# A change to a kernel

A Trainium2 kernel in raw Bass. Each change is traced through the code before it is run; then its result is given, and at the end why.

## The inputs

The reference program's inputs, by name, type and shape:

~~~text
L0_attn_X: float32 [4, 1024, 256]
L0_attn_Wq: float32 [256, 256]
L0_attn_Wk: float32 [256, 256]
L0_attn_Wv: float32 [256, 256]
L0_attn_Wo: float32 [256, 256]
L0_ffn_SU_ug: float32 [256]
L0_ffn_SU_dp: float32 [1024]
L0_ffn_Wscale_ug: float32 [2048]
L0_ffn_Wscale_dp: float32 [256]
L0_ffn_W_up: float32 [1024, 256]
L0_ffn_W_gate: float32 [1024, 256]
L0_ffn_W_down: float32 [256, 1024]
~~~

## The kernel

This version passes the check below. Parts that the changes do not touch are left out, as marked.

~~~python
import concourse.bass as bass
from concourse import mybir
from contextlib import ExitStack
F32 = mybir.dt.float32
F32R = mybir.dt.float32r
BF16 = mybir.dt.bfloat16
ALU = mybir.AluOpType
ACT = mybir.ActivationFunctionType
AX = mybir.AxisListType
P = 128
B, T, D, H, DH = (4, 1024, 256, 16, 16)
INTER = 1024
SCALE = DH ** (-0.5)
EPS = 1e-05
CH = 512
NTOK = B * T
NCHUNK = NTOK // CH
QC = T // CH
TPC = CH // P
DC = D // P
IB = INTER // P
TB = T // P
HG = 4
NG = H // HG
NU = B * NG
NPAIR = HG // 2
SLOT = 64
ROWS = 3 * DH
VW = 2 * DH
HALF = DH // 2
NEG = -1e+30
TILES = []
for i in range(TB):
    for part in range(i // TPC + 1):
        w = min(P * (i + 1) - CH * part, CH)
        TILES += [(i, part, w, (0, 1))] if 2 * w <= CH else [(i, part, w, (0,)), (i, part, w, (1,))]
NT = len(TILES)
# ... lines 38 to 44 stand in the diff
        sem = lambda name: ctx.enter_context(nc.semaphore(name))
        self.ident = sb('ident', [P, P])
        self.one_hot = sb('one_hot', [P, 2 * P], BF16)
# ... lines 48 to 59 stand in the diff
        self.mt_ok = sem('mt_ok')
        self.shift_ok = sem('shift_ok')
def load_qk(eng, scr, q, k, v, done):
    b, g = divmod(v, NG)
    for which, dst in ((0, q), (1, k)):
        for e in range(2):
            src = scr['qk'][which, b, HG * g + e:HG * g + e + 3:2]
# ... lines 67 to 81 stand in the diff
    masked = part == i // TPC
    for n, p in enumerate(pairs):
        for e in range(2):
            if n == 0:
                wait_bank(e)
            rows = slice(SLOT * e, SLOT * e + ROWS)
            last = pe.matmul(ps[:, banks[e], n * w:(n + 1) * w], q[rows, p, i * P:(i + 1) * P],
                             k[rows, p, part * CH:part * CH + w], start=True, stop=not masked)
            if not masked and p == pairs[-1]:
                last.then_inc(done, 1)
        for late in range(2 * masked):
            for e in range(2):
                rows = slice(SLOT * e, SLOT * (e + 1))
                at = SLOT * (1 + e - late)
                end = (n + 1) * w
                last = pe.matmul(ps[:, banks[e], end - P + SLOT * late:end], sh.one_hot[rows, at:at + P],
                                 sh.mask[rows, at + SLOT * late:at + P], start=False, stop=late == 1)
                if late and p == pairs[-1]:
                    last.then_inc(done, 1)
def projection_block(nc, ps, io, scr, sh):
    x_d = io['x'].rearrange('(c t p) d -> c p t d', t=TPC, p=P)
    ctx = ExitStack()
    with ctx:
        sb = lambda name, shape, dt=F32: ctx.enter_context(nc.sbuf_tensor(name, shape, dt))
        sem = lambda name: ctx.enter_context(nc.semaphore(name))
# ... lines 107 to 133 left out
        def variances(dve, c):
            dve.wait_ge(x_in[c % 2], 16 * (c // 2 + 1))
            for t in range(TPC):
                last = dve.bn_stats(stats[:, t, :], x_sb[:, c % 2, t, :])
            last.then_inc(stats_ok, 1)
            dve.wait_ge(stats_ok, c + 1)
            for t in range(TPC):
                last = dve.bn_aggr(moments[:, t, :], stats[:, t, :])
            last.then_inc(moments_ok, 1)
# ... lines 143 to 147 left out
        def normalise(eng, c):
# ... lines 149 to 151 left out
            for t in range(TPC):
                last = eng.tensor_scalar(xn[:, t, :], x_sb[:, c % 2, t, :], moments[:, t, 0:1], rstd[:, t:t + 1],
                                         ALU.subtract, ALU.mult)
            last.then_inc(xn_ok, 1)
        def transposes(pe, c, d, bank):
            pe.wait_ge(xn_ok, c + 1)
            for t in range(TPC):
                last = pe.transpose(ps[:, bank, t * P:(t + 1) * P], xn[:, t, d * P:(d + 1) * P], ident[:, :])
            if d == DC - 1:
                last.then_inc(xt_ok, 1)
        def take_xh(act, c, bank):
            act.wait_ge(xt_ok, c + 1)
            act.copy(xh[c % 2][:, :, :], ps[:, bank:bank + 2, :]).then_inc(xh_ok, 1)
# ... lines 165 to 186 left out
        with raw:
            prep_weights(nc, ps, io, rsb, sh, had, table, scales, su_ug, su_dp, wqkv_hi, wqkv_lo, wug_hi, wug_lo,
                         wd_hi, wd_lo, minus_half, first_chunk)
        NHB = 4
        silu = sb('silu', [P, 2, CH])
        hid = sb('hid', [P, 2, CH])
        hid_hi = sb('hid_hi', [P, NHB, CH], F32R)
# ... lines 194 to 200 stand in the diff
        hh_ok, hl_ok = (sem('hh_ok'), sem('hl_ok'))
# ... lines 202 to 208 stand in the diff
        et_ok, et_read = (sem('early_tile_ok'), sem('early_tile_read'))
        NW = 24
        G_AT = (0, 4, 7, 11, 15, 17, 19, 21)
        U_AT = (1, 5, 8, 12, 16, 18, 20, 22)
        Q_AT, K_AT, V_AT, X_AT = ((2, 3), (9, 10), (6, 23), (13, 14))
        DOWN_AFTER = {8: 0, 10: 1, 12: 2, 16: 3, 18: 4, 20: 5}
        bank_of = lambda n: n % 4
        D_BANK, M_BANK = (4, 6)
        uses = []
        for n, v in enumerate(EARLY_UNITS):
            for k in range(NT):
                uses.append(('tile', v, k))
                if k == 1 and n:
                    uses.append(('rows', EARLY_UNITS[n - 1], 1))
# ... lines 223 to 232 stand in the diff
        @block.sync
        def _(eng):
            load_x(eng, 1)
            def store_kinds(c, which):
                eng.wait_ge(kind_hi_ok, 2 * c + which + 1)
                eng.wait_ge(kind_lo_ok, 2 * c + which + 1)
                b, half = divmod(c, QC)
                images = ((0, 0), (0, 1), (0, 0), (0, 1), (1, 0), (1, 1)) if which == 0 else (
                    (0, 0), (0, 1), (1, 0), (1, 1), (0, 0), (0, 1))
                for n, (low, odd) in enumerate(images):
                    dst = scr['qk'][which, b, :, n * HALF:(n + 1) * HALF, half * CH:(half + 1) * CH]
                    eng.dma_start(dst, kinds[which][:, 2 * low + odd, :].bitcast(F32)).then_inc(qk_out[which], 16)
# ... lines 245 to 252 stand in the diff
            def load_early(v):
                par = v % 2
                if v == EARLY_UNITS[0]:
                    eng.wait_ge(sh.ones_set, 1)
                if turn_of(v) < 2:
                    for which in range(2):
                        eng.wait_ge(qk_out[which], 2 * 6 * 16)
                else:
                    eng.wait_ge(et_ok, 2 * (tile_turn(EARLY_UNITS[turn_of(v) - 2], NT - 1) + 1))
                load_qk(eng, scr, sh.q_s[par], sh.k_s[par], v, sh.qs_in[par])
            for c in range(NCHUNK):
                if c + 2 < NCHUNK:
# ... lines 265 to 271 left out
                if c == 1:
                    load_early(EARLY_UNITS[0])
                    load_early(EARLY_UNITS[1])
                store_v(c, 1)
                if c == 1:
                    for n in range(2):
                        eng.wait_ge(v_out[n], 16 * 2)
                    load_v(eng, scr, sh, 0)
                    load_v(eng, scr, sh, 1)
                if c == 3:
                    load_early(EARLY_UNITS[2])
# ... lines 283 to 306 stand in the diff
                pool.tensor_tensor(hid_lo[:, ib % NHB, :], hid[:, ib % 2, :], hid_hi[:, ib % NHB, :].bitcast(F32),
                                   op=ALU.subtract).then_inc(hl_ok, 1)
            def rotate(c, which):
                pool.wait_ge(turned, 2 * c + which + 1)
                pool.tensor_tensor(rot[:, 0, 0, :], rot[:, 0, 0, :], rot[:, 0, 1, :], op=ALU.subtract)
                pool.tensor_tensor(rot[:, 1, 0, :], rot[:, 1, 0, :], rot[:, 1, 1, :], op=ALU.add).then_inc(rot_ok, 1)
            def kinds_low(c, which):
                pool.wait_ge(kind_hi_ok, 2 * c + which + 1)
                pool.wait_ge(rot_ok, 2 * c + which + 1)
                pool.tensor_tensor(kinds[which][:, 2:4, :], rot[:, :, 0, :], kinds[which][:, 0:2, :].bitcast(F32),
                                   op=ALU.subtract).then_inc(kind_lo_ok, 1)
            for c in range(NCHUNK):
# ... lines 319 to 321 left out
                if c + 1 < NCHUNK:
# ... lines 323 to 325 left out
                hidden_low(c, 2)
                rotate(c, 1)
                hidden_low(c, 3)
# ... lines 329 to 334 stand in the diff
                b, m = divmod(NW * c + n - 4, NW)
                if b == NCHUNK - 1 and m in X_AT:
                    m -= 4
# ... lines 338 to 347 left out
                elif m in V_AT:
                    pe.wait_ge(v_taken, 2 * b + V_AT.index(m) + 1)
                else:
                    pe.wait_ge(xl_ok, b + 2)
            def features(c, n, hi, lo, cols):
                par = c % 2
                wait_bank(c, n)
                terms = [(w, a, d) for d in range(DC) for w, a in ((hi, xh[par]), (hi, xl[par]), (lo, xh[par]))]
                for m, (w, a, d) in enumerate(terms):
                    last = pe.matmul(ps[:, bank_of(n), :], w[:, d, cols], a[:, d, :], start=m == 0,
                                     stop=m == len(terms) - 1)
                return last
            def values(c, n, nth):
                par = c % 2
                wait_bank(c, n)
                for t in range(2):
# ... lines 364 to 366 left out
                    for m, (a, w, d) in enumerate(terms):
                        last = pe.matmul(ps[:, bank_of(n), t * D:(t + 1) * D], a[:, d, tok], w[:, d, 2 * D:],
                                         start=m == 0, stop=m == len(terms) - 1)
                last.then_inc(v_ok, 1)
            def down(c, ib):
# ... lines 372 to 377 left out
                for o in range(DC):
                    cols = slice(o * P, (o + 1) * P)
                    for k, (w, h) in enumerate(((wd_hi, hid_hi), (wd_hi, hid_lo), (wd_lo, hid_hi))):
                        last = pe.matmul(ps[:, D_BANK + o, :], w[:, ib, cols], h[:, r, :],
                                         start=ib == 0 and k == 0, stop=ib == IB - 1 and k == 2)
                last.then_inc(down_ok, 1)
            def early(n):
                kind, v, k = uses[n]
                def bank_free(e):
                    if n and e == 0 and uses[n - 1][0] == 'tile':
                        pe.wait_ge(et_read, tile_turn(*uses[n - 1][1:]) + 1)
                    elif n and e == 0:
                        pe.wait_ge(sh.shift_ok, QC * turn_of(uses[n - 1][1]) + uses[n - 1][2] + 1)
                if kind == 'tile':
                    pe.wait_ge(sh.qs_in[v % 2], 64 * (turn_of(v) // 2 + 1))
# ... lines 393 to 402 left out
            for c in range(NCHUNK):
                pe.wait_ge(xh_ok, c + 1)
                pe.wait_ge(xl_ok, c + 1)
                for n in range(NW):
# ... lines 407 to 412 left out
                    elif n in Q_AT + K_AT:
                        at = (Q_AT + K_AT).index(n) * P
                        last = features(c, n, wqkv_hi, wqkv_lo, slice(at, at + P))
                        if n in (Q_AT[1], K_AT[1]):
                            last.then_inc(qk_ok, 1)
                    elif n in V_AT:
                        values(c, n, V_AT.index(n))
                    elif c + 1 < NCHUNK:
                        wait_bank(c, n)
                        transposes(pe, c + 1, X_AT.index(n), bank_of(n))
# ... lines 423 to 428 left out
                    for use in use_at.get((c, n), ()):
                        early(use)
            down(NCHUNK - 1, IB - 2)
# ... lines 432 to 438 stand in the diff
                if n >= 2:
                    act.wait_ge(hid_ok, n - 1)
                act.activation(silu[:, ib % 2, :], ps[:, bank_of(G_AT[ib]), :], ACT.Silu,
                               scale=ws_ug[:, IB + ib:IB + ib + 1]).then_inc(silu_ok, 1)
            def hidden_high(c, ib):
# ... lines 444 to 446 left out
                    act.wait_ge(down_ok, n - NHB + 1)
                act.copy(hid_hi[:, ib % NHB, :], hid[:, ib % 2, :]).then_inc(hh_ok, 1)
            def take_v(c, n):
# ... lines 450 to 457 stand in the diff
                    act.wait_ge(qk_out[which], 16 * 6 * c)
                act.copy(kinds[which][:, 0:2, :], rot[:, :, 0, :]).then_inc(kind_hi_ok, 1)
            def outer_gate(c):
# ... lines 461 to 463 left out
                for o in range(DC):
                    last = act.activation(y_sb[:, o, :], ps[:, D_BANK + o, :], ACT.Silu, scale=ws_dp[:, o:o + 1])
                last.then_inc(y_ok, 1)
            def early(n):
                kind, v, c = uses[n]
                if kind == 'rows':
                    act.wait_ge(sh.mt_ok, QC * turn_of(v) + c + 1)
                    act.mul(sh.shift[:, v % 4, c, :], ps[0:TPC * HG, M_BANK, 0:P], -1.0).then_inc(sh.shift_ok, 1)
            for c in range(NCHUNK):
                for n in range(NW):
# ... lines 474 to 491 left out
        def _(dve):
            def hidden(c, ib):
# ... lines 494 to 499 left out
                dve.scalar_tensor_tensor(hid[:, ib % 2, :], ps[:, bank_of(U_AT[ib]), :], ws_ug[:, ib:ib + 1],
                                         silu[:, ib % 2, :], ALU.mult, ALU.mult).then_inc(hid_ok, 1)
            def turn(c, which):
                bank = bank_of((Q_AT, K_AT)[which][0])
                pos = slice(c % QC * CH, (c % QC + 1) * CH)
                dve.wait_ge(qk_ok, 2 * c + which + 1)
                if 2 * c + which:
                    dve.wait_ge(kind_lo_ok, 2 * c + which)
                dve.tensor_tensor(rot[:, 0], ps[:, bank:bank + 2, :], table[:, 0:2, pos], op=ALU.mult)
                dve.tensor_tensor(rot[:, 1], ps[:, bank:bank + 2, :], table[:, 1:3, pos], op=ALU.mult).then_inc(turned, 1)
            def early(n):
# ... lines 511 to 516 left out
                if k == 0 and turn_of(v) >= 2:
                    dve.wait_ge(sh.mt_ok, QC * (turn_of(v) - 2) + 1)
# ... lines 519 to 522 left out
                if k == NT - 1:
                    dve.wait_ge(et_read, tile_turn(v, k) + 1)
                    if turn_of(v) >= 2:
                        dve.wait_ge(sh.mt_ok, QC * (turn_of(v) - 1))
# ... lines 527 to 542 left out
def prep_weights(nc, ps, io, sb, sh, had, table, scales, su_ug, su_dp, wqkv_hi, wqkv_lo, wug_hi, wug_lo, wd_hi, wd_lo,
                 minus_half, first_chunk):
    ctx = ExitStack()
    with ctx:
        sem = lambda name: ctx.enter_context(nc.semaphore(name))
# ... lines 548 to 570 left out
        def _(eng):
            eng.dma_start(had[:, :], io['had']).then_inc(small_in, 16)
            eng.dma_start(scales[:, :], io['scales']).then_inc(small_in, 16)
            src = io['wug'].rearrange('(c p) n -> p c n', p=P)
            for i in range(PARTS):
                cols = slice(i * PART, (i + 1) * PART)
                eng.dma_start(wug[:, :, cols], src[:, :, cols]).then_inc(ug_in[i], 16)
# ... lines 578 to 582 left out
        def _(act):
            act.dma_start(wd[:, 0], io['wd'].rearrange('(c p) n -> p c n', p=P)).then_inc(d_in, 16)
            act.wait_ge(scale_ok, 2)
            for n in range(NUG + ND):
                if n == NUG:
                    act.wait_ge(qkv_in, 16)
                    act.copy(wqkv_hi[:, :, :], wqkv[:, :, :]).then_inc(wq_hi, 1)
# ... lines 590 to 592 left out
                if n < NUG:
                    o, cols = (UG[n][0], slice(UG[n][1] * CH, (UG[n][1] + 1) * CH))
                    last = act.mul(wug_hi[:, o, cols], bank, su_ug_s[:, o:o + 1])
                else:
                    for k in range(CH // D):
                        ib = (n - NUG) * (CH // D) + k
                        last = act.mul(wd_hi[:, ib, :], bank[:, k * D:(k + 1) * D], su_dp_s[:, ib:ib + 1])
                last.then_inc(hi_ok, 1)
        @block.gpsimd
        def _(eng):
# ... lines 603 to 608 left out
            for stage in range(3):
# ... lines 610 to 612 left out
                src, dst = (wd[:, i].rearrange('p (a two b) n -> p a two b n', two=2, b=step) for i in (stage % 2, 1 - stage % 2))
                for o, op in ((0, ALU.add), (1, ALU.subtract)):
                    last = eng.tensor_tensor(dst[:, :, o], src[:, :, 0], src[:, :, 1], op=op)
                last.then_inc(d_fold, 1)
                if stage == 1:
                    first_chunk('rsqrt', eng)
# ... lines 619 to 624 stand in the diff
            eng.affine_select(out=sh.mask[:, :], in_=sh.mask[:, :], compare_op=ALU.is_ge, fill=NEG, base=SLOT,
                              pattern=[[-1, 2 * P]], channel_multiplier=1)
            eng.affine_select(out=sh.one_hot[:, :], in_=sh.one_hot[:, :], compare_op=ALU.not_equal, fill=1.0, base=SLOT,
                              pattern=[[-1, 2 * P]], channel_multiplier=1)
        @block.tensor
        def _(pe):
            pe.wait_ge(small_in, 16 * 2)
            for n in range(NUG + ND):
# ... lines 633 to 645 left out
                pe.matmul(ps[:, n % BANKS, :], had[:, :], rhs, start=True, stop=True).then_inc(prod, 1)
        @block.vector
        def _(dve):
# ... lines 649 to 656 left out
            for n in range(NUG + ND):
# ... lines 658 to 665 left out
                if n < NUG:
                    o, cols = (UG[n][0], slice(UG[n][1] * CH, (UG[n][1] + 1) * CH))
                    last = dve.scalar_tensor_tensor(wug_lo[:, o, cols], bank, su_ug_s[:, o:o + 1],
                                                    wug_hi[:, o, cols].bitcast(F32), ALU.mult, ALU.subtract)
                else:
                    for k in range(CH // D):
                        ib = (n - NUG) * (CH // D) + k
                        last = dve.scalar_tensor_tensor(wd_lo[:, ib, :], bank[:, k * D:(k + 1) * D], su_dp_s[:, ib:ib + 1],
                                                        wd_hi[:, ib, :].bitcast(F32), ALU.mult, ALU.subtract)
                last.then_inc(lo_ok, 1)
def attention_block(nc, ps, io, scr, sh):
    out_d = io['out'].rearrange('(o p) (c n) -> c o p n', p=P, n=CH)
    xt_d = io['xt'].rearrange('(o p) (c n) -> c p o n', p=P, n=CH)
    STEPS = [(c, j) for c in range(QC) for j in range(TPC * (c + 1))]
    NS = len(STEPS)
    NSTEP = NS * NU
    LAG = 2
    RING = 3
    first = lambda c, j: max(0, P * j - CH * c)
    diagonal = lambda c, j: P * j >= CH * c
    NDIAG = sum(diagonal(*s) for s in STEPS)
    SUMS = CH * HG * NG // P
    LATE = [(v, k) for v in range(NEARLY, NU) for k in range(NT)]
    START, SPAN = (3, 172)
    tile_step = lambda v, k: START + (NT * (v - NEARLY) + k) * SPAN // len(LATE)
    tiles_at, rows_at = ({}, {})
    for v, k in LATE:
        tiles_at.setdefault(tile_step(v, k), []).append((v, k))
# ... lines 694 to 704 stand in the diff
            chains.setdefault((start + later, what), ch)
    at = lambda g, what: chains.get((g, what))
    WORK = (5, 6, 7)
    S_BANK, PV_BANK = (0, 4)
    order = []
    for g in range(NSTEP):
        tiles = [('tile', v, k, e) for v, k in tiles_of(g) for e in range(2)]
        order += tiles[:4]
        if g in rows_at:
            order.append(('rows',) + rows_at[g])
        order += [('piece', at(g, ('piece', o)), o) for o in range(DC) if at(g, ('piece', o)) is not None]
        order += tiles[4:]
    done_in_steps = {use[1:] for use in order if use[0] == 'piece'}
    order += [('piece', ch, o) for ch in range(NCHUNK) for o in range(DC) if (ch, o) not in done_in_steps]
    turn_bank = {use: WORK[n % len(WORK)] for n, use in enumerate(order)}
    turn_before = {use: order[n - len(WORK)] for n, use in enumerate(order) if n >= len(WORK)}
    ctx = ExitStack()
# ... lines 722 to 738 stand in the diff
        gate_in = sb('gate_in', [P, 2, DC, CH])
# ... lines 740 to 754 stand in the diff
        block = ctx.enter_context(nc.Block())
        def wait_heads(eng, u, c):
            b, g = divmod(u, NG)
# ... lines 758 to 767 stand in the diff
                eng.dma_start(scr['heads'][QC * b + c, g], o_raw[c][:, :]).then_inc(o_out[c][b % 2], 16)
            def load_heads(ch):
# ... lines 770 to 783 stand in the diff
                eng.dma_start(gate_in[:, ch % 2], scr['gate'][ch].rearrange('o p n -> p o n')).then_inc(more_in[ch % 2], 16)
# ... lines 785 to 822 stand in the diff
                    keep_inverse(at(g, 'keep'))
                if at(g, 'spread') is not None:
                    spread_inverse(at(g, 'spread'))
# ... lines 826 to 834 stand in the diff
                for o in range(DC):
                    store_out(ch, o)
            for o in range(DC):
                eng.wait_ge(res_out[o], 16 * NCHUNK)
        @block.gpsimd
        def _(pool):
            def cut_ahead(u, s):
                for p in range(NPAIR):
                    pool.wait_ge(exp_ok, NPAIR * (NS * u + s) + p + 1)
                    v = probs[:, s % RING, p, :, 0:P]
# ... lines 845 to 856 stand in the diff
                    pool.wait_ge(piece_ok, DC * ch)
                pool.tensor_tensor(o_lo[:, :, :], o_n[:, :, :], o_hi[:, :, :].bitcast(F32), op=ALU.subtract).then_inc(low, 1)
# ... lines 859 to 863 left out
                pool.tensor_tensor(res[:, o, :], gated[:, o, :], xt_in[:, ch % 2, o, :], op=ALU.add).then_inc(res_ok, 1)
            for g in range(NSTEP):
# ... lines 866 to 871 stand in the diff
                    low_part(at(g, 'low'))
                for o in range(DC):
                    if at(g, ('sum', o)) is not None:
                        add_x(at(g, ('sum', o)), o)
            for ch in (NCHUNK - 2, NCHUNK - 1):
# ... lines 877 to 881 left out
        def _(pe):
            def wait_turn(use):
                if use not in turn_before:
                    return
                prev = turn_before[use]
                if prev[0] == 'tile':
                    pe.wait_ge(tile_read, 2 * (NT * (prev[1] - NEARLY) + prev[2]) + prev[3] + 1)
                elif prev[0] == 'rows':
                    pe.wait_ge(sh.shift_ok, QC * prev[1] + prev[2] + 1)
# ... lines 891 to 899 stand in the diff
                if c == 0:
                    pe.wait_ge(tile_read, 2 * (NT * (v - NEARLY) + LOW_TILES))
# ... lines 902 to 904 left out
                pe.transpose(ps[0:TPC * HG, turn_bank[use], 0:P], m.rearrange('p h t -> p (h t)'),
                             sh.ident[:, :]).then_inc(sh.mt_ok, 1)
            def scores(u, s, p):
                c, j = STEPS[s]
                par = u % 2
# ... lines 910 to 922 stand in the diff
                pe.wait_ge(exp_ok, NPAIR * (NS * u + s + 1))
# ... lines 924 to 935 stand in the diff
            def piece(ch, o):
                use = ('piece', ch, o)
                wait_turn(use)
                pe.wait_ge(wo_ok, 1)
                pe.wait_ge(high, ch + 1)
                pe.wait_ge(low, ch + 1)
                cols = slice(o * P, (o + 1) * P)
                terms = [(w, a, d) for d in range(DC) for w, a in ((wo_hi, o_hi), (wo_lo, o_hi), (wo_hi, o_lo))]
                for n, (w, a, d) in enumerate(terms):
                    last = pe.matmul(ps[:, turn_bank[use], :], w[:, d, cols], a[:, d, :], start=n == 0,
                                     stop=n == len(terms) - 1)
                last.then_inc(piece_ok, 1)
            for g in range(NSTEP):
                u, s = divmod(g, NS)
                tiles = tiles_of(g)
# ... lines 951 to 971 left out
        def _(act):
            def take_shift(v, c):
                act.wait_ge(sh.mt_ok, QC * v + c + 1)
                act.wait_ge(sh.row_in[c][v % 2], 64 * ((v - 4) // 2 + 1))
                act.mul(sh.shift[:, v % 4, c, :], ps[0:TPC * HG, turn_bank['rows', v, c], 0:P], -1.0).then_inc(sh.shift_ok, 1)
            def exponentials(u, s, p):
                c, j = STEPS[s]
                w = CH - first(c, j)
                act.wait_ge(scored, NPAIR * (NS * u + s) + p + 1)
                if NS * u + s >= RING:
                    act.wait_ge(pv_ok, NS * u + s - RING + 1)
                bank = S_BANK + 2 * p
                act.activation(probs[:, s % RING, p, :, 0:w], ps[:, bank:bank + 2, 0:w], ACT.Exp, scale=SCALE).then_inc(exp_ok, 1)
            def take_heads(u, c):
                act.wait_ge(pv_ok, NS * u + (TPC if c == 0 else NS))
                if u:
                    wait_heads(act, u - 1, c)
                act.copy(o_raw[c][:, :], ps[:, PV_BANK, :]).then_inc(o_taken, 1)
            def high_part(ch):
                act.wait_ge(scaled, ch + 1)
                if ch:
                    act.wait_ge(piece_ok, DC * ch)
                act.copy(o_hi[:, :, :], o_n[:, :, :]).then_inc(high, 1)
            for g in range(NSTEP):
# ... lines 996 to 1002 stand in the diff
                    take_shift(*rows_at[g])
                if s == TPC + 1:
# ... lines 1005 to 1007 left out
                if at(g, 'high') is not None:
                    high_part(at(g, 'high'))
            take_heads(NU - 1, 1)
            for ch in (NCHUNK - 2, NCHUNK - 1):
                high_part(ch)
        @block.vector
        def _(dve):
            def read_tile(v, k):
                i, part, w, pairs = TILES[k]
                n = len(pairs)
                nth = NT * (v - NEARLY) + k
                if k == 0:
                    dve.wait_ge(sh.mt_ok, QC * (v - 2) + 1)
                for e in range(2):
                    dve.wait_ge(tile_ok, 2 * nth + e + 1)
                    out = sh.mx[:, v % 2, 0 if i < TPC else 1 + part, 2 * e + pairs[0]:2 * e + pairs[-1] + 1, i % TPC]
                    dve.tensor_reduce(out, ps[:, turn_bank['tile', v, k, e], 0:n * w].rearrange('p (x k) -> p x k', x=n),
                                      axis=AX.X, op=ALU.max).then_inc(tile_read, 1)
                if k == NT - 1:
                    dve.wait_ge(tile_read, 2 * (nth + 1))
                    dve.wait_ge(sh.mt_ok, QC * (v - 1))
# ... lines 1029 to 1038 stand in the diff
                if ch:
                    dve.wait_ge(res_ok, DC * (ch - 1) + o + 1)
                dve.tensor_tensor(gated[:, o, :], ps[:, turn_bank['piece', ch, o], :], gate_in[:, ch % 2, o, :],
                                  op=ALU.mult).then_inc(gated_ok, 1)
            for g in range(NSTEP):
                u, s = divmod(g, NS)
                for v, k in tiles_of(g)[:2]:
                    read_tile(v, k)
                for o in range(DC):
                    if at(g, ('piece', o)) is not None:
# ... lines 1049 to 1068 stand in the diff
    }
    with nc.psum_tensor('ps', [P, 8, CH], F32) as ps:
        with ExitStack() as ctx:
            sh = Shared(nc, ctx)
            projection_block(nc, ps, io, scr, sh)
            attention_block(nc, ps, io, scr, sh)
def kernel(L0_attn_X, L0_attn_Wq, L0_attn_Wk, L0_attn_Wv, L0_attn_Wo, L0_ffn_SU_ug, L0_ffn_SU_dp, L0_ffn_Wscale_ug,
# ... lines 1076 to 1080 left out
    columns = lambda v: lay(np.asarray(v).reshape(-1, P).T)
# ... lines 1082 to 1085 left out
    theta = np.float32(10000.0) ** (np.float32(-2.0) * np.arange(DH // 2, dtype=np.float32) / np.float32(DH))
    angles = np.arange(T, dtype=np.float32)[:, None] * theta[None, :].astype(np.float32)
    cos, sin = (np.tile(f(angles).astype(np.float32).T, (H, 1)) for f in (np.cos, np.sin))
# ... lines 1089 to 1102 left out
    io = {n: nc.dram_tensor('in_' + n, a.shape, mybir.dt.from_np(a.dtype), kind='ExternalInput').ap()
          for n, a in arrays.items()}
    io['out'] = nc.dram_tensor('out_t', (D, NTOK), F32, kind='ExternalOutput').ap()
# ... lines 1106 to 1108 left out
~~~

## The check

Each version is built for the chip and then run in the instruction-level simulator with its race detector on. The run must end, and the outputs must be finite and agree with the reference within bounds. A version can fail by a data race, a semaphore race, a deadlock, NaN or inf, wrong values, a read of memory that it has not written, or a refusal by the build. The simulator fills memory that was never written with NaN and refuses most reads of bytes that still belong to an earlier tile.

## Change 1, to the kernel above

~~~diff
--- before.py
+++ after.py
@@ -38,7 +38,9 @@
 LOW_TILES = sum(i < TPC for i, _, _, _ in TILES)
 EARLY_UNITS = (2, 3, 0, 1)
 NEARLY = len(EARLY_UNITS)
+NBUF = 5
 turn_of = lambda v: EARLY_UNITS.index(v) if v < NEARLY else v
+loads_to = lambda v: v // NBUF + (2 if v % NBUF < 2 else 1)
 class Shared:
     def __init__(self, nc, ctx):
         sb = lambda name, shape, dt=F32: ctx.enter_context(nc.sbuf_tensor(name, shape, dt))
@@ -48,12 +50,14 @@
         self.mask = sb('mask', [P, 2 * P], BF16)
         self.q_s = [sb(f'q_s{i}', [P, NPAIR, T], F32R) for i in range(2)]
         self.k_s = [sb(f'k_s{i}', [P, NPAIR, T], F32R) for i in range(2)]
-        self.v_ones = [sb(f'v_ones{i}', [P, TB, HG * VW]) for i in range(2)]
+        self.v_raw = [sb(f'v_raw{i}', [P, TB, HG * DH]) for i in range(2)]
+        self.v_ones = [sb(f'v_ones{i}', [P, TB, HG, VW]) for i in range(2)]
         self.shift = sb('shift', [HG * TPC, 4, QC, P], F32R)
         self.mx = sb('mx', [P, 2, 3, HG, TPC])
         self.mx_high = sb('mx_high', [P, 2, HG, TPC])
         self.ones_set = sem('ones_set')
-        self.qs_in = [sem(f'qs_in{i}') for i in range(2)]
+        self.qs_in = [sem(f'qs_in{i}') for i in range(NBUF)]
+        self.v_set = sem('v_set')
         self.v_in = [sem(f'v_in{i}') for i in range(2)]
         self.row_in = [[sem(f'row_in{c}{i}') for i in range(2)] for c in range(QC)]
         self.high_ok = sem('high_ok')
@@ -67,15 +71,19 @@
             eng.dma_start(dst[SLOT * e:SLOT * e + ROWS, :, :].bitcast(F32), src.rearrange('x r t -> r x t')).then_inc(done, 16)
 def load_v(eng, scr, sh, v):
     b, g = divmod(v, NG)
-    eng.dma_start(sh.v_ones[v % 2][:, :, :], scr['v'][b, :, :, g * HG * VW:(g + 1) * HG * VW]).then_inc(sh.v_in[v % 2], 16)
-def load_rows(eng, sh, v, c):
+    eng.dma_start(sh.v_raw[v % 2][:, :, :], scr['v'][b, g]).then_inc(sh.v_in[v % 2], 16)
+def take_values(pool, sh, v):
+    pool.wait_ge(sh.v_in[v % 2], 16 * (v // 2 + 1))
+    pool.tensor_copy(sh.v_ones[v % 2][:, :, :, 0:DH],
+                     sh.v_raw[v % 2][:, :, :].rearrange('p t (h d) -> p t h d', d=DH)).then_inc(sh.v_set, 1)
+def load_rows(eng, sh, q_s, v, c):
     eng.wait_ge(sh.shift_ok, QC * turn_of(v) + c + 1)
     for e in range(2):
         row = SLOT * e + ROWS
         for p in range(NPAIR):
             h = NPAIR * e + p
             src = sh.shift[TPC * h:TPC * (h + 1), v % 4, c, :]
-            dst = sh.q_s[v % 2][row:row + 1, p, c * CH:(c + 1) * CH]
+            dst = q_s[v % NBUF][row:row + 1, p, c * CH:(c + 1) * CH]
             eng.dma_start(dst.bitcast(F32), src.bitcast(F32)).then_inc(sh.row_in[c][v % 2], 16)
 def score_tile(pe, ps, sh, banks, q, k, tile, wait_bank, done):
     i, part, w, pairs = tile
@@ -194,7 +202,7 @@
         hid_lo = sb('hid_lo', [P, NHB, CH], F32R)
         rot = sb('rot', [P, 2, 2, CH])
         kinds = [sb(f'kinds{i}', [P, 4, CH], F32R) for i in range(2)]
-        v_st = sb('v_st', [P, 2, 2, H, VW])
+        v_st = sb('v_st', [P, 2, NG, 2, HG * DH])
         y_sb = sb('y_sb', [P, DC, CH])
         gate_ok, up_ok = (sem('gate_ok'), sem('up_ok'))
         silu_ok, hid_ok = (sem('silu_ok'), sem('hid_ok'))
@@ -202,7 +210,7 @@
         down_ok, y_ok = (sem('down_ok'), sem('y_ok'))
         qk_ok, turned = (sem('qk_ok'), sem('turned'))
         rot_ok, kind_hi_ok, kind_lo_ok = (sem('rot_ok'), sem('kind_hi_ok'), sem('kind_lo_ok'))
-        v_ok, v_taken, v_ones_set = (sem('v_ok'), sem('v_taken'), sem('v_ones_set'))
+        v_ok, v_taken = (sem('v_ok'), sem('v_taken'))
         qk_out = [sem(f'qk_out{i}') for i in range(2)]
         v_out = [sem(f'v_out{i}') for i in range(2)]
         y_out = sem('y_out')
@@ -223,10 +231,10 @@
                 if k == LOW_TILES + 1:
                     uses.append(('rows', v, 0))
         uses.append(('rows', EARLY_UNITS[-1], 1))
-        SPAN = NW * (NCHUNK - 2) - 4
+        START, SPAN = (5, NW * (NCHUNK - 2) - 9)
         use_at = {}
         for n in range(len(uses)):
-            slot = n * SPAN // len(uses)
+            slot = START + n * SPAN // len(uses)
             use_at.setdefault((2 + slot // NW, slot % NW), []).append(n)
         tile_turn = lambda v, k: NT * turn_of(v) + k
         block = ctx.enter_context(nc.Block())
@@ -245,8 +253,9 @@
             def store_v(c, n):
                 eng.wait_ge(v_taken, 2 * c + n + 1)
                 b, half = divmod(c, QC)
-                dst = scr['v'][b, :, TPC * half + 2 * n:TPC * half + 2 * n + 2, :]
-                eng.dma_start(dst, v_st[:, n].rearrange('p t h d -> p t (h d)')).then_inc(v_out[n], 16)
+                dst = scr['v'][b, :, :, TPC * half + 2 * n:TPC * half + 2 * n + 2, :]
+                eng.dma_start(dst.rearrange('g p t n -> p g (t n)'),
+                              v_st[:, n].rearrange('p g t n -> p g (t n)')).then_inc(v_out[n], 16)
             def store_gate(c):
                 eng.wait_ge(y_ok, c + 1)
                 eng.dma_start(scr['gate'][c].rearrange('o p n -> p o n'), y_sb[:, :, :]).then_inc(y_out, 16)
@@ -283,24 +292,18 @@
                 if c == 5:
                     load_early(EARLY_UNITS[3])
                 if c == NCHUNK - 2:
-                    load_rows(eng, sh, EARLY_UNITS[2], 0)
+                    load_rows(eng, sh, sh.q_s, 0, 0)
+            load_rows(eng, sh, sh.q_s, 0, 1)
             store_gate(NCHUNK - 1)
-            load_rows(eng, sh, EARLY_UNITS[2], 1)
-            for half in range(QC):
-                load_rows(eng, sh, EARLY_UNITS[3], half)
             for which in range(2):
                 eng.wait_ge(qk_out[which], 16 * 6 * NCHUNK)
                 eng.wait_ge(v_out[which], 16 * NCHUNK)
                 eng.wait_ge(sh.v_in[which], 16)
                 eng.wait_ge(sh.qs_in[which], 2 * 64)
-                for half in range(QC):
-                    eng.wait_ge(sh.row_in[half][which], 64)
+                eng.wait_ge(sh.row_in[which][0], 64)
             eng.wait_ge(y_out, 16 * NCHUNK)
         @block.gpsimd
         def _(pool):
-            for n in range(2):
-                last = pool.memset(v_st[:, n, :, :, DH:], 1.0)
-            last.then_inc(v_ones_set, 1)
             def hidden_low(c, ib):
                 n = IB * c + ib
                 pool.wait_ge(hh_ok, n + 1)
@@ -329,6 +332,9 @@
                 kinds_low(c, 1)
                 for ib in range(4, IB):
                     hidden_low(c, ib)
+                if c == 3:
+                    take_values(pool, sh, 0)
+                    take_values(pool, sh, 1)
         @block.tensor
         def _(pe):
             def wait_bank(c, n):
@@ -432,7 +438,6 @@
             down(NCHUNK - 1, IB - 1)
         @block.scalar
         def _(act):
-            act.wait_ge(v_ones_set, 1)
             def gate_silu(c, ib):
                 n = IB * c + ib
                 act.wait_ge(gate_ok, n + 1)
@@ -450,8 +455,8 @@
                 act.wait_ge(v_ok, 2 * c + n + 1)
                 if c:
                     act.wait_ge(v_out[n], 16 * c)
-                act.copy(v_st[:, n, :, :, 0:DH], ps[:, bank_of(V_AT[n]), :].rearrange(
-                    'p (t h d) -> p t h d', t=2, d=DH)).then_inc(v_taken, 1)
+                act.copy(v_st[:, n], ps[:, bank_of(V_AT[n]), :].rearrange(
+                    'p (t g n) -> p g t n', t=2, g=NG)).then_inc(v_taken, 1)
             def kinds_high(c, which):
                 act.wait_ge(rot_ok, 2 * c + which + 1)
                 if c:
@@ -619,6 +624,7 @@
             eng.memset(sh.mask[:, :], 0.0)
             eng.memset(sh.one_hot[:, :], 0.0).then_inc(zero_ok, 1)
             for i in range(2):
+                eng.memset(sh.v_ones[i][:, :, :, :], 1.0)
                 last = eng.memset(sh.k_s[i][:, :, :].bitcast(F32), 1.0)
             last.then_inc(sh.ones_set, 1)
             eng.wait_ge(zero_ok, 1)
@@ -694,11 +700,10 @@
         if k in (LOW_TILES - 1, NT - 1):
             rows_at[tile_step(v, k) + 1] = (v, int(k == NT - 1))
     tiles_of = lambda g: tiles_at.get(g, [])
-    chain_at = {NS * (NG * (b + 1) + c): QC * b + c for b in range(B - 1) for c in range(QC)}
-    chain_at[NS * (NU - 1) + 5] = QC * (B - 1)
-    CHAIN = {'load': 3, 'recip': 5, 'keep': 6, 'spread': 8, 'scale': 11, 'high': 12, 'low': 13,
-             ('piece', 0): 15, ('piece', 1): 18, ('sum', 0): 16, ('sum', 1): 19,
-             ('out', 0): 17, ('out', 1): 20}
+    chain_at = {NS * (NG * (b + 1) + 2 * c): QC * b + c for b in range(B - 1) for c in range(QC)}
+    chain_at[NS * (NU - 1) + 4] = QC * (B - 1)
+    CHAIN = {'load': 4, 'recip': 10, 'keep': 11, 'spread': 15, 'scale': 21, 'high': 23, 'low': 23,
+             ('piece', 0): 26, ('piece', 1): 30, ('sum', 0): 28, ('sum', 1): 32, ('out', 0): 30, ('out', 1): 34}
     chains = {}
     for start, ch in chain_at.items():
         for what, later in CHAIN.items():
@@ -722,17 +727,17 @@
     with ctx:
         sb = lambda name, shape, dt=F32: ctx.enter_context(nc.sbuf_tensor(name, shape, dt))
         sem = lambda name: ctx.enter_context(nc.semaphore(name))
-        q_m = [sb(f'q_m{i}', [P, NPAIR, T], F32R) for i in range(2)]
-        k_m = [sb(f'k_m{i}', [P, NPAIR, T], F32R) for i in range(2)]
+        q_s = sh.q_s + [sb(f'q_s{i}', [P, NPAIR, T], F32R) for i in range(2, NBUF)]
+        k_s = sh.k_s + [sb(f'k_s{i}', [P, NPAIR, T], F32R) for i in range(2, NBUF)]
         probs = sb('probs', [P, RING, NPAIR, 2, CH])
         o_raw = [sb(f'o_raw{c}', [P, CH]) for c in range(QC)]
         wo = sb('wo_raw', [P, DC, D])
         wo_hi = sb('wo_hi', [P, DC, D], F32R)
         wo_lo = sb('wo_lo', [P, DC, D], F32R)
-        sums = sb('sums', [P, SUMS])
-        inverse = sb('inverse', [P, SUMS])
-        spread = sb('spread', [P, DC, CH])
-        o_in = sb('o_in', [P, DC, CH])
+        sums = sb('sums', [P, 2, SUMS])
+        inverse = sb('inverse', [P, 2, SUMS])
+        spread = sb('spread', [P, 2, DC, CH])
+        o_in = sb('o_in', [P, 2, DC, CH])
         o_n = sb('o_n', [P, DC, CH])
         o_hi = sb('o_hi', [P, DC, CH], F32R)
         o_lo = sb('o_lo', [P, DC, CH], F32R)
@@ -740,15 +745,16 @@
         xt_in = sb('xt_in', [P, 2, DC, CH])
         gated = sb('gated', [P, DC, CH])
         res = sb('res', [P, DC, CH])
-        qm_in = [sem(f'qm_in{i}') for i in range(2)]
+        ones_in = sem('ones_in')
         tile_ok, tile_read = (sem('tile_ok'), sem('tile_read'))
         scored, exp_ok, cut = (sem('scored'), sem('exp_ok'), sem('cut'))
         pv_ok, o_taken = (sem('pv_ok'), sem('o_taken'))
         o_out = [[sem(f'o_out{c}{i}') for i in range(2)] for c in range(QC)]
         wo_in, wo_hi_ok, wo_ok = (sem('wo_in'), sem('wo_hi_ok'), sem('wo_ok'))
-        sums_in, heads_in, spread_in = (sem('sums_in'), sem('heads_in'), sem('spread_in'))
+        sums_in, heads_in, spread_in = ([sem(f'{name}{i}') for i in range(2)] for name in ('sums_in', 'heads_in', 'spread_in'))
         more_in = [sem(f'more_in{i}') for i in range(2)]
-        inv_ok, inv_out = (sem('inv_ok'), sem('inv_out'))
+        inv_ok = sem('inv_ok')
+        inv_out = [sem(f'inv_out{i}') for i in range(2)]
         scaled, high, low = (sem('scaled'), sem('o_high'), sem('o_low'))
         piece_ok, gated_ok, res_ok = (sem('piece_ok'), sem('gated_ok'), sem('res_ok'))
         res_out = [sem(f'res_out{o}') for o in range(DC)]
@@ -758,10 +764,10 @@
             eng.wait_ge(o_out[c][b % 2], 16 * (NG * (b // 2) + g + 1))
         @block.sync
         def _(eng):
-            def load_max(v):
-                if v >= NEARLY + 2:
-                    eng.wait_ge(tile_ok, 2 * NT * (v - NEARLY - 1))
-                load_qk(eng, scr, q_m[v % 2], k_m[v % 2], v, qm_in[v % 2])
+            def load_unit(v):
+                if v >= NBUF:
+                    eng.wait_ge(scored, NPAIR * NS * (v - NBUF + 1))
+                load_qk(eng, scr, q_s[v % NBUF], k_s[v % NBUF], v, sh.qs_in[v % NBUF])
             def store_heads(u, c):
                 b, g = divmod(u, NG)
                 eng.wait_ge(o_taken, QC * u + c + 1)
@@ -770,14 +776,14 @@
                 b, c = divmod(ch, QC)
                 wait_heads(eng, NG * b + NG - 1, c)
                 heads = scr['heads'][ch].rearrange('g (h r) n -> g h r n', h=HG)
-                if ch:
-                    eng.wait_ge(inv_ok, ch)
-                    eng.wait_ge(scaled, ch)
+                if ch >= 2:
+                    eng.wait_ge(inv_ok, ch - 1)
+                    eng.wait_ge(scaled, ch - 1)
                 src = heads[:, :, DH, :].rearrange('g h (k n) -> (g h) k n', n=SUMS)
-                eng.dma_start(sums[:, :], src).then_inc(sums_in, 16)
+                eng.dma_start(sums[:, ch % 2], src).then_inc(sums_in[ch % 2], 16)
                 for o in range(DC):
                     src = heads[NG // DC * o:NG // DC * (o + 1), :, 0:DH, :].rearrange('g h r n -> (g h) r n')
-                    eng.dma_start(o_in[:, o, :], src).then_inc(heads_in, 16)
+                    eng.dma_start(o_in[:, ch % 2, o, :], src).then_inc(heads_in[ch % 2], 16)
                 if ch >= 2:
                     eng.wait_ge(gated_ok, DC * (ch - 1))
                     eng.wait_ge(res_ok, DC * (ch - 1))
@@ -785,38 +791,42 @@
                 eng.dma_start(xt_in[:, ch % 2], xt_d[ch]).then_inc(more_in[ch % 2], 16)
             def keep_inverse(ch):
                 eng.wait_ge(inv_ok, ch + 1)
-                eng.dma_start(scr['inv'][ch].rearrange('h (k n) -> (h k) n', n=SUMS), inverse[:, :]).then_inc(inv_out, 16)
+                eng.dma_start(scr['inv'][ch].rearrange('h (k n) -> (h k) n', n=SUMS), inverse[:, ch % 2]).then_inc(inv_out[ch % 2], 16)
             def spread_inverse(ch):
-                eng.wait_ge(inv_out, 16 * (ch + 1))
-                if ch:
-                    eng.wait_ge(scaled, ch)
+                eng.wait_ge(inv_out[ch % 2], 16 * (ch // 2 + 1))
+                if ch >= 2:
+                    eng.wait_ge(scaled, ch - 1)
                 for o in range(DC):
                     src = scr['inv'][ch, H // DC * o:H // DC * (o + 1), :].rearrange('h (one n) -> h one n', one=1)
-                    eng.dma_start(spread[:, o, :], src.to_broadcast([H // DC, DH, CH])).then_inc(spread_in, 16)
+                    eng.dma_start(spread[:, ch % 2, o, :], src.to_broadcast([H // DC, DH, CH])).then_inc(spread_in[ch % 2], 16)
             def store_out(ch, o):
                 eng.wait_ge(res_ok, DC * ch + o + 1)
                 eng.dma_start(out_d[ch, o], res[:, o, :]).then_inc(res_out[o], 16)
-            load_max(NEARLY)
-            load_max(NEARLY + 1)
+            load_unit(NEARLY)
+            for half in range(QC):
+                load_rows(eng, sh, q_s, 1, half)
+            for v in range(2, NEARLY):
+                load_unit(v)
+            for i in range(2, NBUF):
+                for e in range(2):
+                    row = SLOT * e + ROWS
+                    eng.dma_start(k_s[i][row:row + 1, :, :].bitcast(F32), k_s[0][row:row + 1, :, :].bitcast(F32)).then_inc(ones_in, 16)
             eng.dma_start(wo[:, :, :], io['wo'].rearrange('(c p) n -> p c n', p=P)).then_inc(wo_in, 16)
             for g in range(NSTEP):
                 u, s = divmod(g, NS)
+                if s == 0 and 1 <= u < NU - NBUF + 1:
+                    load_unit(u + NBUF - 1)
                 if s == 0 and 1 <= u < NU - 1:
-                    eng.wait_ge(scored, NPAIR * NS * u)
-                    load_qk(eng, scr, sh.q_s[(u + 1) % 2], sh.k_s[(u + 1) % 2], u + 1, sh.qs_in[(u + 1) % 2])
-                    load_rows(eng, sh, u + 1, 0)
-                if s == 2 and 1 <= u < NU - 1:
-                    eng.wait_ge(pv_ok, NS * u)
-                    load_v(eng, scr, sh, u + 1)
+                    load_rows(eng, sh, q_s, u + 1, 0)
+                if s == 5 and u < NU - 2:
+                    eng.wait_ge(sh.v_set, u + 1)
+                    load_v(eng, scr, sh, u + 2)
                 if s == 2 and u:
                     store_heads(u - 1, 1)
                 if s == 6:
                     store_heads(u, 0)
                 if s == 8 and 1 <= u < NU - 1:
-                    load_rows(eng, sh, u + 1, 1)
-                for v, k in tiles_of(g):
-                    if k == NT - 1 and v + 2 < NU:
-                        load_max(v + 2)
+                    load_rows(eng, sh, q_s, u + 1, 1)
                 if at(g, 'load') is not None:
                     load_heads(at(g, 'load'))
                 if at(g, 'keep') is not None:
@@ -826,9 +836,10 @@
                 for o in range(DC):
                     if at(g, ('out', o)) is not None:
                         store_out(at(g, ('out', o)), o)
+            keep_inverse(NCHUNK - 2)
             store_heads(NU - 1, 1)
+            load_heads(NCHUNK - 1)
             spread_inverse(NCHUNK - 2)
-            load_heads(NCHUNK - 1)
             keep_inverse(NCHUNK - 1)
             spread_inverse(NCHUNK - 1)
             for ch in (NCHUNK - 2, NCHUNK - 1):
@@ -845,12 +856,12 @@
                     pool.affine_select(out=v, in_=v, compare_op=ALU.is_ge, fill=0.0, base=0, pattern=[[0, 2], [1, P]],
                                        channel_multiplier=-1).then_inc(cut, 1)
             def scale_heads(ch):
-                pool.wait_ge(heads_in, 16 * DC * (ch + 1))
-                pool.wait_ge(spread_in, 16 * DC * (ch + 1))
+                pool.wait_ge(heads_in[ch % 2], 16 * DC * (ch // 2 + 1))
+                pool.wait_ge(spread_in[ch % 2], 16 * DC * (ch // 2 + 1))
                 if ch:
                     pool.wait_ge(high, ch)
                     pool.wait_ge(low, ch)
-                pool.tensor_tensor(o_n[:, :, :], o_in[:, :, :], spread[:, :, :], op=ALU.mult).then_inc(scaled, 1)
+                pool.tensor_tensor(o_n[:, :, :], o_in[:, ch % 2], spread[:, ch % 2], op=ALU.mult).then_inc(scaled, 1)
             def low_part(ch):
                 pool.wait_ge(high, ch + 1)
                 if ch:
@@ -866,6 +877,9 @@
                 u, s = divmod(g, NS)
                 if diagonal(*STEPS[s]):
                     cut_ahead(u, s)
+                if s == 4 and 1 <= u < NU - 1:
+                    pool.wait_ge(pv_ok, NS * u)
+                    take_values(pool, sh, u + 1)
                 if at(g, 'scale') is not None:
                     scale_heads(at(g, 'scale'))
                 if at(g, 'low') is not None:
@@ -891,9 +905,9 @@
                 else:
                     pe.wait_ge(gated_ok, DC * prev[1] + prev[2] + 1)
             def max_tile(v, k):
-                pe.wait_ge(qm_in[v % 2], 64 * ((v - NEARLY) // 2 + 1))
+                pe.wait_ge(sh.qs_in[v % NBUF], 64 * loads_to(v))
                 banks = [turn_bank['tile', v, k, e] for e in range(2)]
-                score_tile(pe, ps, sh, banks, q_m[v % 2], k_m[v % 2], TILES[k], lambda e: wait_turn(('tile', v, k, e)), tile_ok)
+                score_tile(pe, ps, sh, banks, q_s[v % NBUF], k_s[v % NBUF], TILES[k], lambda e: wait_turn(('tile', v, k, e)), tile_ok)
             def max_rows(v, c):
                 use = ('rows', v, c)
                 wait_turn(use)
@@ -910,13 +924,15 @@
                 if u or s:
                     pe.wait_ge(exp_ok, NPAIR * (NS * u + s - 1) + p + 1)
                 if j == 0 and p == 0:
-                    pe.wait_ge(sh.qs_in[par], 64 * (u // 2 + (2 if u >= 2 else 2)))
+                    pe.wait_ge(sh.qs_in[u % NBUF], 64 * loads_to(u))
+                    if u >= 2:
+                        pe.wait_ge(ones_in, 2 * (NBUF - 2) * 16)
                     pe.wait_ge(sh.row_in[c][par], 64 * (u // 2 + 1))
                 q0 = CH * c + first(c, j)
                 for e in range(2):
                     rows = slice(SLOT * e, SLOT * e + ROWS + 1)
-                    last = pe.matmul(ps[:, S_BANK + 2 * p + e, 0:CH - first(c, j)], sh.k_s[par][rows, p, j * P:(j + 1) * P],
-                                     sh.q_s[par][rows, p, q0:(c + 1) * CH], start=True, stop=True)
+                    last = pe.matmul(ps[:, S_BANK + 2 * p + e, 0:CH - first(c, j)], k_s[u % NBUF][rows, p, j * P:(j + 1) * P],
+                                     q_s[u % NBUF][rows, p, q0:(c + 1) * CH], start=True, stop=True)
                 last.then_inc(scored, 1)
             def weigh(u, s):
                 c, j = STEPS[s]
@@ -924,12 +940,12 @@
                 if diagonal(c, j):
                     pe.wait_ge(cut, NPAIR * (NDIAG * u + sum(diagonal(*x) for x in STEPS[:s + 1])))
                 if s == 0:
-                    pe.wait_ge(sh.v_in[u % 2], 16 * (u // 2 + 1))
+                    pe.wait_ge(sh.v_set, u + 1)
                 if j == 0 and QC * u + c:
                     pe.wait_ge(o_taken, QC * u + c)
                 for h in range(HG):
                     last = pe.matmul(ps[VW * h:VW * (h + 1), PV_BANK, first(c, j):CH],
-                                     sh.v_ones[u % 2][:, j, VW * h:VW * (h + 1)],
+                                     sh.v_ones[u % 2][:, j, h, :],
                                      probs[:, s % RING, h // 2, h % 2, 0:CH - first(c, j)],
                                      start=j == 0, stop=j == TPC * (c + 1) - 1)
                 last.then_inc(pv_ok, 1)
@@ -996,7 +1012,7 @@
                 u, s = divmod(g, NS)
                 for p in range(NPAIR):
                     exponentials(u, s, p)
-                if g == 3:
+                if g == NS:
                     act.wait_ge(wo_in, 16)
                     act.copy(wo_hi[:, :, :], wo[:, :, :]).then_inc(wo_hi_ok, 1)
                 if g in rows_at:
@@ -1029,10 +1045,10 @@
                     dve.tensor_tensor(sh.mx_high[:, v % 2], sh.mx[:, v % 2, 1], sh.mx[:, v % 2, 2],
                                       op=ALU.max).then_inc(sh.high_ok, 1)
             def invert(ch):
-                dve.wait_ge(sums_in, 16 * (ch + 1))
-                if ch:
-                    dve.wait_ge(inv_out, 16 * ch)
-                dve.reciprocal(inverse[:, :], sums[:, :]).then_inc(inv_ok, 1)
+                dve.wait_ge(sums_in[ch % 2], 16 * (ch // 2 + 1))
+                if ch >= 2:
+                    dve.wait_ge(inv_out[ch % 2], 16 * (ch // 2))
+                dve.reciprocal(inverse[:, ch % 2], sums[:, ch % 2]).then_inc(inv_ok, 1)
             def gate_piece(ch, o):
                 dve.wait_ge(piece_ok, DC * ch + o + 1)
                 dve.wait_ge(more_in[ch % 2], 32 * (ch // 2 + 1))
@@ -1049,20 +1065,21 @@
                         gate_piece(at(g, ('piece', o)), o)
                 for v, k in tiles_of(g)[2:]:
                     read_tile(v, k)
-                if g == 4:
+                if g == NS + 1:
                     dve.wait_ge(wo_hi_ok, 1)
                     dve.tensor_tensor(wo_lo[:, :, :], wo[:, :, :], wo_hi[:, :, :].bitcast(F32), op=ALU.subtract).then_inc(wo_ok, 1)
                 if at(g, 'recip') is not None:
                     invert(at(g, 'recip'))
+            invert(NCHUNK - 2)
+            invert(NCHUNK - 1)
             for o in range(DC):
                 gate_piece(NCHUNK - 2, o)
-            invert(NCHUNK - 1)
             for o in range(DC):
                 gate_piece(NCHUNK - 1, o)
 def build(nc, io):
     scr = {
         'qk': nc.dram_tensor('scr_qk', (2, B, H, ROWS, T), F32).ap(),
-        'v': nc.dram_tensor('scr_v', (B, P, TB, H * VW), F32).ap(),
+        'v': nc.dram_tensor('scr_v', (B, NG, P, TB, HG * DH), F32).ap(),
         'gate': nc.dram_tensor('scr_gate', (NCHUNK, DC, P, CH), F32).ap(),
         'heads': nc.dram_tensor('scr_heads', (NCHUNK, NG, P, CH), F32).ap(),
         'inv': nc.dram_tensor('scr_inv', (NCHUNK, H, CH), F32).ap(),
~~~

### Trace

1. The diff in order.
- NBUF=5 and `loads_to` are added.
- Shared: `v_raw` is new, `v_ones` becomes 4-D, `qs_in` goes from 2 to 5 semaphores, `v_set` is new.
- `load_v` fills `v_raw`; `take_values` on GpSimd copies it into `v_ones`; `load_rows` takes a `q_s` list and indexes it by `v % NBUF`.
- Projection: `v_st` layout, `v_ones_set` and its memset removed, early-use slots shifted by START=5, `store_v` layout, only unit 0's rows loaded here, `take_values` for units 0 and 1 at c == 3, `take_v` layout.
- Prep: `v_ones` memset to 1.0.
- Attention: `chain_at` and CHAIN get new timings; `q_m`/`k_m` become `q_s`/`k_s` 2 to 4; `sums`, `inverse`, `spread`, `o_in` get two slots with paired semaphores; `ones_in` is new; `load_unit` replaces `load_max`.
- Attention, also: tail order on sync and Vector, `wo` split moved to g == NS, NS+1, `scr['v']` reshaped.

2. Buffers by unit. EARLY_UNITS (2,3,0,1) load into slots 0,1,0,1, so `qs_in[0]` and `qs_in[1]` reach 128. `loads_to(0)` = 2 and `loads_to(1)` = 2, matching. Units 4, 2, 3 load into slots 4, 2, 3 once, and `loads_to` gives 1. Unit 5 goes to slot 0 at u=1, and `loads_to(5)` = 3, that is 192. The range `1 <= u < NU - NBUF + 1` is u = 1..11, giving units 5..15. All sixteen units are covered.

3. Is a slot overwritten while still read? `eng.wait_ge(scored, NPAIR * NS * (v - NBUF + 1))` for v=5 is 24, all scores of unit 0. The tile reads of that unit come before its row loads and thus before its scores. Closed by that wait. For u = 12..14 no `load_unit` runs, so `load_rows(u+1, 0)` loses the scored wait. Row 48 of slot 13 % 5 = 3 was last read by unit 8, whose scores were awaited when unit 13 loaded. On `row_in[0][1]`, PE's unit-11 wait came before pv step 3 of unit 11, which `store_heads(11, 0)` already awaited through `o_taken`. Closed.

4. Ones rows. Slots 2..4 get partitions 48 and 112 of `k_s` by six DMAs from `k_s[0]`, and PE waits `ones_in` for 2*3*16 = 96 from u=2. Six times 16 is 96. `load_qk` writes 0..47 and 64..111 only, so the source rows are not overwritten. Closed.

5. Values. `take_v` reads PSUM offset t*256 + g*64 + n, consistent with t=2, g=4. The store's `(t n)` run is 2*64 contiguous on both sides. `load_v(u+2)` waits `v_set` >= u+1, so `v_raw[u%2]` has been copied. `take_values(u+1)` waits `pv_ok` NS*u, so unit u-1 has finished with that `v_ones` slot. The ones columns come from the prep memset, on the same engine and earlier. GpSimd touches only SBUF here, as the Trainium skill's PSUM page requires. `v_st` no longer needs ones, since `take_v` writes it all. Closed.

6. Space. Attention gains 6*8192 of new slots against 4*8192 removed, plus about 9 KiB of doubled buffers. The printed shared and attention buffers total 51200 plus 138240 = 189440 bytes, against about 212992 usable per the Trainium skill's SBUF page. The attention phase is not near the limit.

7. Projection rows. `load_rows(0, 0)` at c=6 waits `shift_ok` 5, and `load_rows(0, 1)` waits 6. The early uses end below slot 5+135 = 140, as before, and these rows come from slots around 84 and 106, in chunks 5 and 6. No cycle is visible.

8. Chain timings. NS = 4 + 8 = 12, NU = 16, so NSTEP = 192. `chain_at` with `2 * c` starts chunks 0..5 at 48, 72, 96, 120, 144 and 168. Chunk 6 starts at 12*15 + 4 = 184. First trip, chunk 0: load 52, recip 58, scale 69, piece 74 and 78, out 78 and 82. Chunk 4: piece 170 and 174, sum 172 and 176, out 174 and 178. All lie inside 192.

9. Does chunk 5 fit? Load 172, recip 178, keep 179, spread 183, scale 189, high and low 191. Then ('piece', 0) is 168+26 = 194, ('piece', 1) 198, sums 196 and 200, outs 198 and 202. All six exceed 191. The loops are `for g in range(NSTEP)`, so `at(g, ...)` never meets those keys. In the old table the last full chain started at 156 and ended at 176, so it fitted.

10. Does a tail pick chunk 5 up? Sync's tail is `for ch in (NCHUNK - 2, NCHUNK - 1): ... store_out(ch, o)`, chunks 6 and 7 only. Vector's tail calls `gate_piece(NCHUNK - 2, o)` and `gate_piece(NCHUNK - 1, o)`. `order` lists leftover pieces, which includes (5, 0) and (5, 1), but only for bank turns. PE's tail is left out; it might or might not issue piece(5, o). GpSimd's tail names chunks 6 and 7 in its loop header. So no printed line gates, sums or stores chunk 5.

11. Following the counts. `gated_ok` stands at DC*5 = 10 after the steps. Sync's `load_heads(6)` at step 188 needs `gated_ok` and `res_ok` at 10, so it passes. In the tail, `load_heads(7)` needs `gated_ok >= DC * 6` = 12. Vector meanwhile runs `invert(6)`, `invert(7)`, then `gate_piece(6, 0)`, which waits `piece_ok` 13 and `res_ok >= DC * 5 + 1` = 11. `res_ok` is 10, and the missing sum of chunk 5 is the eleventh; the next sums need further gated pieces. If PE omits piece(5, o), Scalar's `high_part(6)` also waits `piece_ok` 12 against 10.

12. Could a skewed count free it? Even if every tail call ran, `store_out` would be issued for chunks 0..4, 6 and 7, seven per half, and `res_out[o]` would reach 112. Sync ends on `eng.wait_ge(res_out[o], 16 * NCHUNK)` = 128. That cannot be met whatever the hidden PE lines do.

13. Remaining places: the two-slot `sums`, `o_in`, `spread` and `inverse` waits use 16*(ch//2+1) and reuse after `ch - 1` counts. They agree for ch = 2 and ch = 4.

14. Weighing. The slot reuse, ones rows and value path close on their waits. The dropped second half of chunk 5's chain is certain on every schedule: Vector, sync and their dependants wait for counts nobody produces. The forecast is a hang in the attention tail, with no earlier fault found.

Verdict before the run: it deadlocks (chance of passing: 3 in 100).

### Result

The version deadlocked.

~~~text
DeadlockException: Deadlock detected!
simulate(): machine quiescent with 5 timeline(s) still parked — deadlock:
  Core 0: DVE waits for PE, PE waits for ACT, ACT waits for PL, PL waits for SP, SP waits for DVE.
  Core 0: DVE is stuck at I-12769 (EventSemaphore, just before kernel.py:1057): piece_ok (Sem195) is 10 and must be >= 13. PE I-10325 (Matmult, kernel.py:961) would add 1, but comes 6 instructions after I-10319, where PE is stuck; 3 more instructions would add to it.
  Core 0: PE is stuck at I-10319 (EventSemaphore, just before kernel.py:961): o_high (Sem193) is 6 and must be >= 7. ACT I-11691 (TensorCopy, kernel.py:1010) would add 1, but comes 1 instruction after I-11690, where ACT is stuck; 1 more instruction would add to it.
  Core 0: ACT is stuck at I-11690 (EventSemaphore, just before kernel.py:1010): scaled (Sem192) is 6 and must be >= 7. PL I-5676 (TensorTensor, kernel.py:864) would add 1, but comes 1 instruction after I-5675, where PL is stuck; 1 more instruction would add to it.
  Core 0: PL is stuck at I-5675 (EventSemaphore, just before kernel.py:864): spread_in0 (Sem185) is 96 and must be >= 128. SP I-5015 (DMACopy, kernel.py:801) would add 16, but comes 4 instructions after I-5010, where SP is stuck; 1 more instruction would add to it.
  Core 0: SP is stuck at I-5010 (EventSemaphore, just before kernel.py:790): gated_ok (Sem196) is 10 and must be >= 12. DVE I-12770 (TensorTensor, kernel.py:1057) would add 1, but comes 1 instruction after I-12769, where DVE is stuck; 3 more instructions would add to it.
~~~

## Trying a fix

Steps 9 to 12 found it: `chain_at` starts chunk 5 at 168, so its pieces miss all 192 steps. Hence `piece_ok` and `gated_ok` stand at 10 against 13 and 12. Chunk 5 needs a start from 143, once its heads are stored, to 157; dropping the factor 2 gives 156.

~~~diff
--- before.py
+++ after.py
@@ -701,5 +701,5 @@
             rows_at[tile_step(v, k) + 1] = (v, int(k == NT - 1))
     tiles_of = lambda g: tiles_at.get(g, [])
-    chain_at = {NS * (NG * (b + 1) + 2 * c): QC * b + c for b in range(B - 1) for c in range(QC)}
+    chain_at = {NS * (NG * (b + 1) + c): QC * b + c for b in range(B - 1) for c in range(QC)}
     chain_at[NS * (NU - 1) + 4] = QC * (B - 1)
     CHAIN = {'load': 4, 'recip': 10, 'keep': 11, 'spread': 15, 'scale': 21, 'high': 23, 'low': 23,
~~~

Chunk 5 now loads at 160, after `store_heads(11, 1)` at 146, and its last store is at 190, so `gated_ok` and `res_ok` reach 12 before the tail. Chunks of a pair now overlap, twelve steps apart; the two slots of `sums`, `o_in`, `spread` and `inverse` cover that, and `scale_heads` waits for `high` and `low` before refilling `o_n`. The changed turns of the WORK banks and the left-out lines remain the risk, but a modest one. Chance of passing: 90 in 100.

The patched version passed the check.

The run confirms that the patch, which starts chunk 5 at 156 and also moves chunk 1 to 60 and chunk 3 to 108, ends the hang; no chip ran it. The patch cures the fault and gives up only the 24-step spacing within a pair. "from 143" is too low: that start precedes chunk 4's 144, and `scale_heads(5)` at 164 would wait for `low` 5 ahead of `low_part(4)` at 167 on the same engine. The step loops show no other chain running past the end without a tail.

## Why change 1 failed

The code decides the case: a stage keyed at or beyond NSTEP is not emitted by the step loops, and the tails issue only the last two chunks. Without chunk 5's gates, sync stands in `load_heads(7)` at `gated_ok` 12, ahead of `spread_inverse(6)`, for which `scale_heads(6)`, `high_part(6)`, `piece(6, 0)` and `gate_piece(6, 0)` wait in turn. Before the change, chunks of a pair started one unit apart under a shorter CHAIN, so the last full chain ended inside the loop. A chip would hang too, since the waits are semaphore waits in the program.

The trace in hindsight. The forecast of a hang was right. Steps 8 to 11 decided it.

Step 14 says "wait for counts nobody produces". Four pending gates would take `gated_ok` from 10 to 14 and four pending pieces would take `piece_ok` to 14; they sit behind the cycle.

Step 13 says of `inverse` "reuse after `ch - 1` counts"; its reuse waits `inv_out[ch % 2]` at `16 * (ch // 2)`, 16 for ch = 2. The same step gives `16*(ch//2+1)` for `o_in` and `spread` too; their waits on `heads_in` and `spread_in` are `16 * DC * (ch // 2 + 1)`, twice that.

Step 10 left PE's omitted tail open. The message settles it: PE is parked waiting for `o_high` 7 with `piece_ok` at 10, so chunk 5's pieces had not been issued. The final `res_out` count of step 12, 112 against 128, was not reached, because SP parked earlier.

To carry over. When a change shifts a table of step-keyed pipeline stages, add each start to the largest offset and compare it with the loop's step count. For any stage that falls outside, check that the tail of the engine that runs it issues it.
